# A change to a kernel

A Trainium2 kernel in raw Bass. Each change is traced through the code before it is run; then its result is given, and at the end why.

## The inputs

The reference program's inputs, by name, type and shape:

~~~text
L0_attn_x: float32 [4, 1024, 128]
L0_attn_Wq: float32 [128, 128]
L0_attn_bq: float32 [128]
L0_attn_Wk: float32 [128, 128]
L0_attn_bk: float32 [128]
L0_attn_Wv: float32 [128, 128]
L0_attn_bv: float32 [128]
L0_attn_Wo: float32 [128, 128]
L0_attn_bo: float32 [128]
L0_ffn_weight: float32 [128, 128]
L0_ffn_bias: float32 [128]
L0_ffn_delta_w: float32 [128, 4]
L0_ffn_delta_act: float32 [1]
~~~

## The kernel

This version passes the check below. Parts that the changes do not touch are left out, as marked.

~~~python
import math
from contextlib import ExitStack
import concourse.bass as bass
from concourse import mybir
F32 = mybir.dt.float32
BF16 = mybir.dt.bfloat16
I32 = mybir.dt.int32
ALU = mybir.AluOpType
ACT = mybir.ActivationFunctionType
AX = mybir.AxisListType
B, L, D = 4, 1024, 128
HEADS, HD = 16, 8
SLOTS = 4
HPS = HEADS // SLOTS
HALF = L // 2
KT = L // 128
HALVES = 2 * SLOTS
TOTAL_HALVES = B * HALVES
PAIRS = 16
TERMS = [(0, 0), (0, 1), (0, 2), (1, 0), (1, 1), (2, 0)]
PROD_ROWS = HD * len(TERMS)
BIAS_ROWS = 3
SHIFT_ROWS = 2
MAX_K = PROD_ROWS + BIAS_ROWS
EXP_K = MAX_K + SHIFT_ROWS
ODD = 64
VW = 32
BLK = 32
NBLK = D // BLK
FP4_MAX = 6.0
TINY = 1e-30
EPS = 1e-5
EXPONENT = 0x7F800000
ROUND = 1.5 * 2.0 ** 23 * 0.5
QSCALE = 1.0 / math.sqrt(HD)
V_TAIL = ["sums_inverted", "attended", "residual1", "stats1", "moments1", "normed1", "amax", "amax_kept", "power", "scale",
          "inverse", "factor", "clipped", "exponents", "rounder", "residual2", "stats2", "moments2", "normed2"]
G_TAIL = ["x_biased", "var1", "rstd1", "z", "normed1_biased", "rounded_up", "rounded", "quantised", "var2", "rstd2"]
def v_tail(tb, step):
    return tb * len(V_TAIL) + V_TAIL.index(step) + 1
def g_tail(tb, step):
    return tb * len(G_TAIL) + G_TAIL.index(step) + 1
def max_slot(k):
    return (2 * k + (k >= 8)) % 3
def exp_slot(k):
    return (2 * k + 1 + (k >= 8)) % 3
OTHER_SLOT = 16 % 3
def layer(nc, x, Wq, bq, Wk, bk, Wv, bv, Wo, bo, Wf, bf_, dw, da, key_rows, one_rows, ident_f, ident_b, out):
    q_rows = nc.dram_tensor("query_rows", (B, PROD_ROWS, HEADS, L), BF16, kind="Internal").ap()
    k_rows = nc.dram_tensor("key_rows_scratch", (B, PROD_ROWS, HEADS, L), BF16, kind="Internal").ap()
    shift_dram = nc.dram_tensor("shift_scratch", (TOTAL_HALVES, 32, 128), BF16, kind="Internal").ap()
    heads_dram = nc.dram_tensor("head_outputs", (B, SLOTS, 128, L), F32, kind="Internal").ap()
    ctx = ExitStack()
    with ctx:
        def sb(name, shape, dt=F32):
            return ctx.enter_context(nc.sbuf_tensor(name, shape, dt))
        def sem(name):
            return ctx.enter_context(nc.semaphore(name))
        q_stack = sb("q_stack", [128, SLOTS, HPS, L], BF16)
        k_stack = sb("k_stack", [128, SLOTS, HPS, HALF], BF16)
        v_stage = sb("v_stage", [128, SLOTS, KT, HPS, VW])
        probs = sb("probs", [128, PAIRS, 2, HALF])
        neg_max = sb("neg_max", [128, 2, 16])
        shift_parts = sb("shift_parts", [128, 32], BF16)
        shift_turned = sb("shift_turned", [128, 32], BF16)
        heads_sb = sb("heads_sb", [128, 2, HALF])
        x_in = sb("x_in", [128, KT, D])
        xT = sb("xT", [128, L])
        q_full = sb("q_full", [128, L])
        k_full = sb("k_full", [128, L])
        rest = sb("rest", [128, L])
# ... lines 72 to 74 left out
        numer = sb("numer", [128, L])
        denom = sb("denom", [128, L])
        x_res = sb("x_res", [128, KT, D])
        res = sb("res", [128, KT, D])
        stats = sb("stats", [128, KT, 6])
        moments = sb("moments", [128, KT, 2])
        var_eps = sb("var_eps", [128, KT])
        rstd = sb("rstd", [128, KT])
        normed = sb("normed", [128, KT, D])
        normed_b = sb("normed_b", [128, KT, D])
        amax = sb("amax", [128, KT * NBLK])
        power = sb("power", [128, KT * NBLK])
        scale = sb("scale", [128, KT * NBLK])
        inv = sb("inv", [128, KT * NBLK])
        z = sb("z", [128, KT, D])
        rounder = denom[:, :].rearrange("p (t d) -> p t d", t=KT)
        xq = sb("xq", [128, KT, D], BF16)
        xqT = sb("xqT", [128, L], BF16)
        w_in = res[:, 0:4, :]
        wT = sb("wT", [128, 4, D])
        wf, wf_z, wf_g, wfT = (normed[:, n, :] for n in range(4))
        wf_small = sb("wf_small", [128, 5, NBLK])
        wf_parts = sb("wf_parts", [128, 3, D], BF16)
        idf = sb("idf", [128, 128])
        idb = sb("idb", [128, 128], BF16)
        bias_cols = sb("bias_cols", [128, 3])
        bias_all = sb("bias_all", [128, 3, D])
# ... lines 102 to 107 left out
        psum = ctx.enter_context(nc.psum_tensor("psum", [128, 8, 512], F32))
        head_sum = psum[:, 6:8, :]
        def ring(s):
            return psum[:, 2 * s:2 * s + 2, :]
        w_loaded = sem("w_loaded")
        consts_loaded = sem("consts_loaded")
        x_loaded = sem("x_loaded")
        stack_loaded = [sem(f"stack_loaded{i}") for i in range(SLOTS)]
        stack_consts = sem("stack_consts")
        q_saved, k_saved = sem("q_saved"), sem("k_saved")
        shift_saved = sem("shift_saved")
        shift_loaded = [sem(f"shift_loaded{i}") for i in range(2)]
# ... lines 120 to 123 left out
        max_ready, max_taken = sem("max_ready"), sem("max_taken")
        scores_ready, probs_ready = sem("scores_ready"), sem("probs_ready")
# ... lines 126 to 128 left out
        xT_ready, xT_copied = sem("xT_ready"), sem("xT_copied")
        q_ready, q_copied, k_ready, k_copied = sem("q_ready"), sem("q_copied"), sem("k_ready"), sem("k_copied")
        v_ready, v_copied = sem("v_ready"), sem("v_copied")
        parts_v, parts_g = sem("parts_v"), sem("parts_g")
        tail_v, tail_g = sem("tail_v"), sem("tail_g")
        o_ready, xqT_ready, xqT_copied, f_ready = sem("o_ready"), sem("xqT_ready"), sem("xqT_copied"), sem("f_ready")
        prep_v, prep_w, prep_wf, prep_act = sem("prep_v"), sem("prep_w"), sem("prep_wf"), sem("prep_act")
        ones_set = sem("ones_set")
        W_LOADS, CONST_LOADS = 16 * 5, 16 * 9
        def has_max(h):
            return h + 2 < TOTAL_HALVES
        block = ctx.enter_context(nc.Block())
        @block.sync
        def _(sp):
            def load_x(nb):
                if not (isinstance(nb, int) and nb == 0):
                    sp.wait_ge(xT_ready, nb)
                sp.dma_start(x_in[:, :, :], x[nb, :, :].rearrange("(t p) d -> p t d", p=128)).then_inc(x_loaded, 16)
            def save_parts(nb, rows, parts, done, count):
                sp.wait_ge(parts_g, nb * 4 + count)
                for t, term in enumerate(TERMS):
                    part = term[0] if rows is q_rows else term[1]
                    sp.dma_start(rows[nb, HD * t:HD * (t + 1), :, :].rearrange("d h t -> h d t"),
                                 parts[:, part, :]).then_inc(done, 16)
            def load_stack(nb, slot):
                if not (isinstance(nb, int) and nb == 0):
                    sp.wait_ge(scores_ready, (nb - 1) * HALVES * PAIRS + (2 * slot + 2) * PAIRS)
                sp.wait_ge(q_saved, (nb + 1) * 16 * len(TERMS))
                sp.wait_ge(k_saved, (nb + 1) * 16 * len(TERMS))
                hs = slice(HPS * slot, HPS * (slot + 1))
                for n, row in enumerate((0, ODD)):
                    sp.dma_start(q_stack[row:row + PROD_ROWS, slot, :, :], q_rows[nb, :, hs, :])\
                      .then_inc(stack_loaded[slot], 16)
                    sp.dma_start(k_stack[row:row + PROD_ROWS, slot, :, :],
                                 k_rows[nb, :, hs, n * HALF:(n + 1) * HALF]).then_inc(stack_loaded[slot], 16)
            def place_shift(b, h):
                H = b * HALVES + h
                slot, qh = h // 2, h % 2
                sp.wait_ge(shift_trn, H + 1)
                sp.dma_start(shift_dram[H, :, :].rearrange("c (g r) -> g c r", g=4), shift_turned[:, :])\
                  .then_inc(shift_saved, 16)
                sp.wait_ge(shift_saved, 16 * (H + 1))
                src = shift_dram[H, :, :].rearrange("(s h t) q -> s h (t q)", s=2, h=HPS)
                for row in (MAX_K, ODD + MAX_K):
                    sp.dma_start(q_stack[row:row + SHIFT_ROWS, slot, :, qh * HALF:(qh + 1) * HALF], src)\
                      .then_inc(shift_loaded[h % 2], 16)
            def save_heads(b, h):
                sp.wait_ge(heads_copied, b * HALVES + h + 1)
                sp.dma_start(heads_dram[b, h // 2, :, (h % 2) * HALF:(h % 2 + 1) * HALF], heads_sb[:, h % 2, :])\
                  .then_inc(heads_saved[h % 2], 16)
            def load_residual(tb):
                if not (isinstance(tb, int) and tb == 0):
                    sp.wait_ge(max_taken, (tb + 1) * HALVES * PAIRS)
                sp.dma_start(x_res[:, :, :], x[tb, :, :].rearrange("(t p) d -> p t d", p=128))\
                  .then_inc(x_res_loaded, 16)
            def load_heads(tb):
                for p in range(2):
                    sp.wait_ge(heads_saved[p], 16 * SLOTS * (tb + 1))
                if not (isinstance(tb, int) and tb == 0):
                    sp.wait_ge(scores_ready, (tb + 1) * HALVES * PAIRS)
                rows = heads_dram[tb, :, :, :].rearrange("s (h r) t -> (s h) r t", r=VW)
                sp.dma_start(denom[:, :], rows[:, HD:2 * HD, :]).then_inc(heads_loaded, 16)
                sp.dma_start(numer[:, :], rows[:, 0:HD, :]).then_inc(heads_loaded, 16)
            def store_out(tb):
                sp.wait_ge(tail_v, v_tail(tb, "normed2"))
                sp.dma_start(out[tb, :, :].rearrange("(t p) d -> p t d", p=128), res[:, :, :])\
                  .then_inc(res_free, 16)
            load_x(0)
            sp.dma_start(idf[:, :], ident_f).then_inc(w_loaded, 16)
            for n, w in enumerate((Wq, Wk, Wv, Wo)):
                sp.dma_start(w_in[:, n, :], w).then_inc(w_loaded, 16)
            sp.dma_start(bias_cols[:, 0:1], bq.rearrange("(p o) -> p o", o=1)).then_inc(consts_loaded, 16)
            sp.dma_start(bias_cols[:, 1:2], bk.rearrange("(p o) -> p o", o=1)).then_inc(consts_loaded, 16)
            sp.dma_start(wf, Wf).then_inc(consts_loaded, 16)
            sp.dma_start(deltas[:, 0:NBLK], dw).then_inc(consts_loaded, 16)
            sp.dma_start(deltas[:, NBLK:NBLK + 1], da.partition_broadcast(128)).then_inc(consts_loaded, 16)
            for n, v in enumerate((bv, bo, bf_)):
                sp.dma_start(bias_all[:, n, :], v.partition_broadcast(128)).then_inc(consts_loaded, 16)
            sp.dma_start(idb[:, :], ident_b).then_inc(consts_loaded, 16)
            for n, row in enumerate((0, ODD)):
                sp.dma_start(q_stack[row + PROD_ROWS:row + MAX_K, :, :, :], one_rows).then_inc(stack_consts, 16)
                sp.dma_start(k_stack[row + PROD_ROWS:row + EXP_K, :, :, :],
                             key_rows[:, :, :, n * HALF:(n + 1) * HALF].rearrange("r s h t -> r (s h) t"))\
                  .then_inc(stack_consts, 16)
            save_parts(0, q_rows, q_parts, q_saved, 2)
            save_parts(0, k_rows, k_parts, k_saved, 4)
            for slot in range(SLOTS):
                load_stack(0, slot)
            place_shift(0, 0)
            def batch_row(b, first, last):
# ... lines 219 to 250 left out
            load_residual(B - 1)
            load_heads(B - 1)
            store_out(B - 1)
            sp.wait_ge(res_free, 16 * (B + 1))
        @block.tensor
        def _(pe):
            def scores_unit(dst, stat, mov, rows):
                for n, row in enumerate((0, ODD)):
                    mm = nc.tensor.matmul(dst[:, n, :], stat(row, row + rows), mov(row, row + rows),
                                          start=True, stop=True)
                return mm
            def max_unit(h, k, s):
                slot, head, qt = h // 2, k // 4, k % 4
                q0 = (h % 2) * HALF + qt * 128
                scores_unit(ring(s), lambda a, z: q_stack[a:z, slot, head, q0:q0 + 128],
                            lambda a, z: k_stack[a:z, slot, head, :], MAX_K).then_inc(max_ready, 1)
            def exp_unit(h, k, s):
                slot, qh, tp, head = h // 2, h % 2, k // 4, k % 4
                scores_unit(ring(s), lambda a, z: k_stack[a:z, slot, head, tp * 128:(tp + 1) * 128],
                            lambda a, z: q_stack[a:z, slot, head, qh * HALF:(qh + 1) * HALF], EXP_K)\
                    .then_inc(scores_ready, 1)
            def weigh_values(b, h, kt):
                H = b * HALVES + h
                slot = h // 2
                pe.wait_ge(probs_ready, H * PAIRS + 4 * (kt // 2) + 4)
                if kt == 0:
                    if h % 2 == 0:
                        pe.wait_ge(v_staged, b * SLOTS + slot + 1)
                    if not (isinstance(H, int) and H < 2):
                        pe.wait_ge(heads_copied, H - 1)
                for head in range(HPS):
                    mm = nc.tensor.matmul(head_sum[32 * head:32 * head + VW, h % 2, :],
                                          v_stage[:, slot, kt, head, :],
                                          probs[:, 4 * (kt // 2) + head, kt % 2, :],
                                          start=(kt == 0), stop=(kt == KT - 1))
                mm.then_inc(pv_done, 1)
            def turn_x(nb, s):
                pe.wait_ge(x_loaded, 16 * (nb + 1))
                for t in range(KT):
                    mm = nc.tensor.transpose(ring(s)[:, t // 4, (t % 4) * 128:(t % 4 + 1) * 128],
                                             x_in[:, t, :], idf[:, :])
                mm.then_inc(xT_ready, 1)
            def project(nb, s, w, ready):
                pe.wait_ge(xT_copied, nb + 1)
                for n in range(2):
                    mm = nc.tensor.matmul(ring(s)[:, n, :], wT[:, w, :], xT[:, n * 512:(n + 1) * 512],
                                          start=True, stop=True)
                mm.then_inc(ready, 1)
            def project_values(nb, s):
                pe.wait_ge(xT_copied, nb + 1)
                for t in range(KT):
                    mm = nc.tensor.matmul(ring(s)[:, t // 4, (t % 4) * 128:(t % 4 + 1) * 128],
                                          xT[:, t * 128:(t + 1) * 128], wT[:, 2, :], start=True, stop=True)
                mm.then_inc(v_ready, 1)
            def project_out(tb, s):
                pe.wait_ge(tail_v, v_tail(tb, "attended"))
                for t in range(KT):
                    mm = nc.tensor.matmul(ring(s)[:, t // 4, (t % 4) * 128:(t % 4 + 1) * 128],
                                          numer[:, t * 128:(t + 1) * 128], wT[:, 3, :], start=True, stop=True)
                mm.then_inc(o_ready, 1)
            def turn_quantised(tb, s):
                pe.wait_ge(tail_g, g_tail(tb, "quantised"))
                dst = ring(s)[:, 0, :].bitcast(BF16)
                for t in range(KT):
                    mm = nc.tensor.transpose(dst[:, t * 128:(t + 1) * 128], xq[:, t, :], idb[:, :])
                mm.then_inc(xqT_ready, 1)
            def linear(tb, s):
                pe.wait_ge(xqT_copied, tb + 1)
                for t in range(KT):
                    for n in range(3):
                        mm = nc.tensor.matmul(ring(s)[:, t // 4, (t % 4) * 128:(t % 4 + 1) * 128],
                                              xqT[:, t * 128:(t + 1) * 128], wf_parts[:, n, :],
                                              start=(n == 0), stop=(n == 2))
                mm.then_inc(f_ready, 1)
            pe.wait_ge(w_loaded, W_LOADS)
            turn_x(0, 0)
            for n in range(4):
                mm = nc.tensor.transpose(psum[:, 6, n * 128:(n + 1) * 128], w_in[:, n, :], idf[:, :])
            mm.then_inc(prep_w, 1)
            pe.wait_ge(prep_v, 1)
            project(0, 1, 0, q_ready)
            project(0, 2, 1, k_ready)
            project_values(0, 0)
            pe.wait_ge(prep_wf, 1)
            nc.tensor.transpose(psum[:, 7, 0:128], wf_z, idf[:, :]).then_inc(prep_w, 1)
            pe.wait_ge(stack_consts, 16 * 4)
            pe.wait_ge(stack_loaded[0], 16 * 4)
            for m in range(2 * PAIRS):
                if m == 0:
                    pe.wait_ge(v_copied, 1)
                elif m == 1:
                    pe.wait_ge(q_copied, 1)
                elif m == 2:
                    pe.wait_ge(k_copied, 1)
                else:
                    pe.wait_ge(max_taken, m - 2)
                max_unit(m // PAIRS, m % PAIRS, m % 3)
            def batch_row(b, first, last):
                nb, tb = b + 1, b - 1
                for h in range(HALVES):
                    H = b * HALVES + h
                    with_max = not last or h + 2 < HALVES
                    mb, mh = (b, h + 2) if h + 2 < HALVES else (nb, h + 2 - HALVES)
                    other = [not last, not last, not last, not first, not last, False, not first, not first][h]
                    for k in range(PAIRS):
                        g = H * PAIRS + k
                        if with_max:
                            if k == 0 and mh % 2 == 0:
                                pe.wait_ge(stack_loaded[mh // 2], (mb + 1) * 16 * 4)
                            if first and h == 0 and k < 2:
                                pe.wait_ge(max_taken, 2 * PAIRS - 1)
                            elif k == 8:
                                pe.wait_ge(max_taken, g + 2 * PAIRS)
                            else:
                                pe.wait_ge(probs_ready, g - 1)
                            if k == 9 and other:
                                wait_other(b, h)
                            max_unit(mh, k, max_slot(k))
                        if k == 0:
                            pe.wait_ge(shift_loaded[h % 2], 32 * ((b * HALVES + h) // 2 + 1)
                                       if isinstance(b, int) else 32 * (b * SLOTS + h // 2 + 1))
                        if k == 8:
                            pe.wait_ge(probs_ready, g)
                        elif with_max:
                            pe.wait_ge(max_taken, g + 2 * PAIRS)
                        else:
                            if k == 0:
                                pe.wait_ge(max_taken, TOTAL_HALVES * PAIRS)
                            pe.wait_ge(probs_ready, g - 2)
                            if k == 10 and other:
# ... lines 381 to 406 left out
            def wait_other(b, h):
                nb, tb = b + 1, b - 1
                if h == 0:
                    pe.wait_ge(xT_copied, nb + 1)
                if h == 1:
                    pe.wait_ge(q_copied, nb + 1)
                if h == 2:
                    pe.wait_ge(k_copied, nb + 1)
                if h == 3:
                    pe.wait_ge(tail_v, v_tail(tb, "residual1"))
                if h == 4:
                    pe.wait_ge(v_copied, nb + 1)
                if h == 6:
                    pe.wait_ge(xqT_copied, tb + 1)
                if h == 7:
                    pe.wait_ge(tail_v, v_tail(tb, "residual2"))
# ... lines 423 to 426 left out
            for kt in (KT - 2, KT - 1):
                weigh_values(B - 1, HALVES - 1, kt)
            pe.wait_ge(probs_ready, TOTAL_HALVES * PAIRS)
            project_out(B - 1, 0)
            turn_quantised(B - 1, 1)
            linear(B - 1, 2)
        @block.scalar
        def _(act):
            def flat(t):
                return t.rearrange("p a b -> p (a b)")
            def copy_xT(nb, s):
                act.wait_ge(xT_ready, nb + 1)
                if not (isinstance(nb, int) and nb == 0):
                    act.wait_ge(v_ready, nb)
                nc.scalar.activation(xT[:, :], flat(ring(s)), ACT.Identity).then_inc(xT_copied, 1)
            def copy_q(nb, s):
                act.wait_ge(q_ready, nb + 1)
                if not (isinstance(nb, int) and nb == 0):
                    act.wait_ge(parts_g, 4 * nb)
                nc.scalar.activation(q_full[:, :], flat(ring(s)), ACT.Identity,
                                     bias=bias_cols[:, 2:3], scale=QSCALE).then_inc(q_copied, 1)
            def copy_k(nb, s):
                act.wait_ge(k_ready, nb + 1)
                if not (isinstance(nb, int) and nb == 0):
                    act.wait_ge(parts_g, 4 * nb)
                nc.scalar.activation(k_full[:, :].rearrange("p (e t r) -> p e t r", e=2, r=128),
                                     flat(ring(s)).rearrange("p (t e r) -> p e t r", e=2, r=128),
                                     ACT.Identity, bias=bias_cols[:, 1:2]).then_inc(k_copied, 1)
            def copy_v(nb, s):
                act.wait_ge(v_ready, nb + 1)
                if not (isinstance(nb, int) and nb == 0):
                    act.wait_ge(v_staged, nb * SLOTS)
                nc.scalar.activation(flat(v_full[:, :, :]), flat(ring(s)), ACT.Identity).then_inc(v_copied, 1)
            def copy_xqT(tb, s):
                act.wait_ge(xqT_ready, tb + 1)
                nc.scalar.activation(xqT[:, :], ring(s)[:, 0, :].bitcast(BF16), ACT.Identity).then_inc(xqT_copied, 1)
            def copy_heads(b, h):
                H = b * HALVES + h
                act.wait_ge(pv_done, (H + 1) * KT)
                if not (isinstance(H, int) and H < 2):
                    act.wait_ge(heads_saved[h % 2], 16 * (b * SLOTS + h // 2))
                nc.scalar.activation(heads_sb[:, h % 2, :], head_sum[:, h % 2, :], ACT.Identity)\
                    .then_inc(heads_copied, 1)
            act.wait_ge(consts_loaded, CONST_LOADS)
            nc.scalar.activation(tanhs[:, :], deltas[:, :], ACT.Tanh, scale=4.0).then_inc(prep_act, 1)
            act.wait_ge(prep_act, 1)
            nc.scalar.activation(tweak[:, :], tanhs[:, :], ACT.Exp, scale=0.5 * math.log(2.0)).then_inc(prep_act, 1)
            nc.scalar.activation(bias_cols[:, 2:3], bias_cols[:, 0:1], ACT.Identity, scale=QSCALE)\
                .then_inc(prep_act, 1)
# ... lines 476 to 480 left out
            def batch_row(b, first, last):
                nb, tb = b + 1, b - 1
                for h in range(HALVES):
                    H = b * HALVES + h
                    for k in range(PAIRS):
                        act.wait_ge(scores_ready, H * PAIRS + k + 1)
                        if not (first and h == 0):
                            act.wait_ge(pv_done, (H - 1) * KT + 2 * (k // 4) + 2)
# ... lines 489 to 510 left out
            copy_xqT(B - 1, 1)
        @block.vector
        def _(dve):
            def flat(t):
                return t.rearrange("p a b -> p (a b)")
            def blocks(t):
                return t[:, :, :].rearrange("p t (n e) -> p (t n) e", e=BLK)
            def take_max(mb, mh, k, s):
                Hm = mb * HALVES + mh
                dve.wait_ge(max_ready, Hm * PAIRS + k + 1)
                if k == 0 and not (isinstance(Hm, int) and Hm < 2):
                    dve.wait_ge(shift_lo, Hm - 1)
                nc.vector.tensor_reduce(neg_max[:, mh % 2, k:k + 1], flat(ring(s)), op=ALU.max, axis=AX.X,
                                        negate=True).then_inc(max_taken, 1)
            def shift_high(b, h):
                H = b * HALVES + h
                dve.wait_ge(max_taken, (H + 1) * PAIRS)
                if not (isinstance(H, int) and H == 0):
                    dve.wait_ge(shift_trn, H)
                nc.vector.tensor_copy(shift_parts[:, 0:16], neg_max[:, h % 2, :]).then_inc(shift_hi, 1)
            def shift_turn(b, h):
                H = b * HALVES + h
                dve.wait_ge(shift_lo, H + 1)
                if not (isinstance(H, int) and H == 0):
                    dve.wait_ge(shift_saved, 16 * H)
                nc.vector.transpose(shift_turned[:, :], shift_parts[:, :]).then_inc(shift_trn, 1)
            def q_hi(nb):
                dve.wait_ge(q_copied, nb + 1)
                if not (isinstance(nb, int) and nb == 0):
                    dve.wait_ge(q_saved, nb * 16 * len(TERMS))
                nc.vector.tensor_copy(q_parts[:, 0, :], q_full[:, :]).then_inc(parts_v, 1)
            def q_mid(nb):
                dve.wait_ge(parts_g, 4 * nb + 1)
                nc.vector.tensor_copy(q_parts[:, 1, :], rest[:, :]).then_inc(parts_v, 1)
            def k_hi(nb):
                dve.wait_ge(k_copied, nb + 1)
                if not (isinstance(nb, int) and nb == 0):
                    dve.wait_ge(k_saved, nb * 16 * len(TERMS))
                nc.vector.tensor_copy(k_parts[:, 0, :], k_full[:, :]).then_inc(parts_v, 1)
            def k_mid(nb):
                dve.wait_ge(parts_g, 4 * nb + 3)
                nc.vector.tensor_copy(k_parts[:, 1, :], rest[:, :]).then_inc(parts_v, 1)
            def invert_sums(tb):
                dve.wait_ge(heads_loaded, 32 * (tb + 1))
                nc.vector.reciprocal(denom[:, :], denom[:, :]).then_inc(tail_v, 1)
            def attended(tb):
                dve.wait_ge(tail_v, v_tail(tb, "sums_inverted"))
                nc.vector.tensor_tensor(numer[:, :], numer[:, :], denom[:, :], ALU.mult).then_inc(tail_v, 1)
            def residual1(tb, s):
                dve.wait_ge(o_ready, tb + 1)
                dve.wait_ge(tail_g, g_tail(tb, "x_biased"))
                dve.wait_ge(res_free, 16 * (tb + 1))
                nc.vector.tensor_tensor(flat(res[:, :, :]), flat(ring(s)), flat(x_res[:, :, :]), ALU.add)\
                    .then_inc(tail_v, 1)
            def row_stats(tb, after, done):
                dve.wait_ge(tail_v, v_tail(tb, after))
                for t in range(KT):
                    last = nc.vector.bn_stats(stats[:, t, :], res[:, t, :])
                last.then_inc(tail_v, 1)
            def wait_stats(tb, which):
                dve.wait_ge(tail_v, v_tail(tb, which))
            def row_moments():
                for t in range(KT):
                    last = nc.vector.bn_aggr(moments[:, t, :], stats[:, t, :])
                last.then_inc(tail_v, 1)
            def normalise(tb, g_step, dst):
                dve.wait_ge(tail_g, g_tail(tb, g_step))
                for t in range(KT):
                    last = nc.vector.tensor_scalar(dst[:, t, :], res[:, t, :], moments[:, t, 0:1], rstd[:, t:t + 1],
                                                   ALU.subtract, ALU.mult)
                last.then_inc(tail_v, 1)
            def block_amax(tb):
                dve.wait_ge(tail_v, v_tail(tb, "normed1"))
                nc.vector.tensor_reduce(amax[:, :], blocks(normed), op=ALU.max, axis=AX.X,
                                        apply_absolute_value=True).then_inc(tail_v, 1)
            def amax_kept(tb):
                dve.wait_ge(tail_v, v_tail(tb, "amax"))
                nc.vector.tensor_scalar(amax[:, :], amax[:, :], TINY, None, ALU.max).then_inc(tail_v, 1)
            def block_power(tb):
                dve.wait_ge(tail_v, v_tail(tb, "amax_kept"))
                nc.vector.tensor_scalar(power[:, :].bitcast(I32), amax[:, :].bitcast(I32), EXPONENT, None,
                                        ALU.bitwise_and).then_inc(tail_v, 1)
            def block_scale(tb):
                dve.wait_ge(tail_v, v_tail(tb, "power"))
                nc.vector.tensor_scalar(scale[:, :], power[:, :], 0.25, None, ALU.mult).then_inc(tail_v, 1)
            def block_inverse(tb):
                dve.wait_ge(tail_v, v_tail(tb, "scale"))
                nc.vector.reciprocal(inv[:, :], scale[:, :]).then_inc(tail_v, 1)
            def block_factor(tb):
                dve.wait_ge(tail_v, v_tail(tb, "inverse"))
                nc.vector.tensor_scalar(inv[:, :], inv[:, :], inv_tweak[:, 0:1], None, ALU.mult).then_inc(tail_v, 1)
            def clip(tb):
                dve.wait_ge(tail_g, g_tail(tb, "z"))
                nc.vector.tensor_scalar(flat(z[:, :, :]), flat(z[:, :, :]), FP4_MAX, -FP4_MAX, ALU.min, ALU.max)\
                    .then_inc(tail_v, 1)
            def exponents(tb):
                dve.wait_ge(tail_v, v_tail(tb, "clipped"))
                nc.vector.tensor_scalar(flat(rounder[:, :, :]).bitcast(I32), flat(z[:, :, :]).bitcast(I32),
                                        EXPONENT, None, ALU.bitwise_and).then_inc(tail_v, 1)
            def make_rounder(tb):
                dve.wait_ge(tail_v, v_tail(tb, "exponents"))
                nc.vector.tensor_scalar(flat(rounder[:, :, :]), flat(rounder[:, :, :]), 1.0, ROUND, ALU.max, ALU.mult)\
                    .then_inc(tail_v, 1)
            def residual2(tb, s):
                dve.wait_ge(f_ready, tb + 1)
                dve.wait_ge(tail_g, g_tail(tb, "normed1_biased"))
                nc.vector.scalar_tensor_tensor(out=flat(res[:, :, :]), in0=flat(ring(s)),
                                               scalar=tweak[:, NBLK:NBLK + 1], in1=flat(normed_b[:, :, :]),
                                               op0=ALU.mult, op1=ALU.add).then_inc(tail_v, 1)
            done = [0]
            def chain(ins):
                done[0] += 1
                ins.then_inc(prep_v, 1)
                dve.wait_ge(prep_v, done[0])
            dve.wait_ge(prep_w, 1)
            chain(nc.vector.tensor_copy(flat(wT[:, :, :]), psum[:, 6, :]))
            nc.vector.memset(eps_t[:, :], EPS).then_inc(res_free, 16)
            nc.vector.memset(minus_half[:, :], -0.5)
            nc.vector.memset(v_stage[:, :, :, :, :].rearrange("p s t h c -> p (s t h) c")[:, :, HD:VW], 1.0)\
                .then_inc(ones_set, 1)
            q_hi(0)
            q_mid(0)
# ... lines 633 to 757 left out
            normalise(tb, "rstd2", res)
        @block.gpsimd
        def _(pool):
            def flat(t):
                return t.rearrange("p a b -> p (a b)")
            def blocks(t):
                return t[:, :, :].rearrange("p t (n e) -> p (t n) e", e=BLK)
            each = [128, KT * NBLK, BLK]
            def shift_low(b, h):
                H = b * HALVES + h
                pool.wait_ge(shift_hi, H + 1)
                nc.gpsimd.tensor_tensor(shift_parts[:, 16:32], neg_max[:, h % 2, :], shift_parts[:, 0:16],
                                        ALU.subtract).then_inc(shift_lo, 1)
            def q_rest(nb):
                pool.wait_ge(parts_v, 4 * nb + 1)
                if not (isinstance(nb, int) and nb == 0):
                    pool.wait_ge(parts_g, 4 * nb)
                nc.gpsimd.tensor_tensor(rest[:, :], q_full[:, :], q_parts[:, 0, :], ALU.subtract).then_inc(parts_g, 1)
            def q_lo(nb):
                pool.wait_ge(parts_v, 4 * nb + 2)
                nc.gpsimd.tensor_tensor(q_parts[:, 2, :], rest[:, :], q_parts[:, 1, :], ALU.subtract)\
                    .then_inc(parts_g, 1)
            def k_rest(nb):
                pool.wait_ge(parts_v, 4 * nb + 3)
                pool.wait_ge(parts_g, 4 * nb + 2)
                nc.gpsimd.tensor_tensor(rest[:, :], k_full[:, :], k_parts[:, 0, :], ALU.subtract).then_inc(parts_g, 1)
            def k_lo(nb):
                pool.wait_ge(parts_v, 4 * nb + 4)
                nc.gpsimd.tensor_tensor(k_parts[:, 2, :], rest[:, :], k_parts[:, 1, :], ALU.subtract)\
                    .then_inc(parts_g, 1)
            def stage_values(nb, slot):
                pool.wait_ge(v_copied, nb + 1)
                if not (isinstance(nb, int) and nb == 0):
                    pool.wait_ge(pv_done, (nb - 1) * HALVES * KT + (2 * slot + 2) * KT)
                cols = slice(slot * HPS * HD, (slot + 1) * HPS * HD)
                for t in range(KT):
                    last = nc.gpsimd.tensor_tensor(
                        v_stage[:, slot, t, :, 0:HD], v_full[:, t, cols].rearrange("p (h d) -> p h d", d=HD),
                        bias_all[:, 0, cols].rearrange("p (h d) -> p h d", d=HD), ALU.add)
                last.then_inc(v_staged, 1)
            def x_biased(tb):
                pool.wait_ge(x_res_loaded, 16 * (tb + 1))
                nc.gpsimd.tensor_tensor(x_res[:, :, :], x_res[:, :, :],
                                        bias_all[:, 1:2, :].broadcast_to([128, KT, D]), ALU.add).then_inc(tail_g, 1)
            def root(tb, v_step, g_step):
                pool.wait_ge(tail_v, v_tail(tb, v_step))
                nc.gpsimd.tensor_tensor(var_eps[:, :], moments[:, :, 1], eps_t[:, :], ALU.add).then_inc(tail_g, 1)
                pool.wait_ge(tail_g, g_tail(tb, g_step))
                nc.gpsimd.tensor_tensor(rstd[:, :], var_eps[:, :], minus_half[:, :], ALU.pow).then_inc(tail_g, 1)
            def make_z(tb):
                pool.wait_ge(tail_v, v_tail(tb, "factor"))
                nc.gpsimd.tensor_tensor(blocks(z), blocks(normed), inv[:, :].unsqueeze(2).broadcast_to(each),
                                        ALU.mult).then_inc(tail_g, 1)
            def normed1_biased(tb):
                nc.gpsimd.tensor_tensor(normed_b[:, :, :], normed[:, :, :],
                                        bias_all[:, 2:3, :].broadcast_to([128, KT, D]), ALU.add).then_inc(tail_g, 1)
            def round_up(tb):
                pool.wait_ge(tail_v, v_tail(tb, "rounder"))
                nc.gpsimd.tensor_tensor(flat(z[:, :, :]), flat(z[:, :, :]), flat(rounder[:, :, :]), ALU.add)\
                    .then_inc(tail_g, 1)
            def round_back(tb):
                pool.wait_ge(tail_g, g_tail(tb, "rounded_up"))
                nc.gpsimd.tensor_tensor(flat(z[:, :, :]), flat(z[:, :, :]), flat(rounder[:, :, :]), ALU.subtract)\
                    .then_inc(tail_g, 1)
            def quantised(tb):
                pool.wait_ge(tail_g, g_tail(tb, "rounded"))
                nc.gpsimd.tensor_tensor(blocks(xq), blocks(z), scale[:, :].unsqueeze(2).broadcast_to(each),
                                        ALU.mult).then_inc(tail_g, 1)
            q_rest(0)
            q_lo(0)
            k_rest(0)
            k_lo(0)
            pool.wait_ge(ones_set, 1)
            for slot in range(SLOTS):
                stage_values(0, slot)
# ... lines 833 to 879 left out
def kernel(L0_attn_x, L0_attn_Wq, L0_attn_bq, L0_attn_Wk, L0_attn_bk, L0_attn_Wv, L0_attn_bv, L0_attn_Wo,
# ... lines 881 to 883 left out
    import concourse.bacc as bacc
    from concourse.bass_utils import run_bass_kernel_spmd
    bf16 = ml_dtypes.bfloat16
    f32 = np.float32
    slopes = np.power(f32(2.0), np.linspace(-4.0, -0.3, HEADS).astype(f32)).astype(f32)
    bias = -(slopes[:, None] * np.arange(L, dtype=f32)[None, :]).astype(f32)
    bias = bias.reshape(HEADS, KT // 2, 2, 128).transpose(0, 2, 1, 3).reshape(HEADS, L)
    rows = []
    for _ in range(BIAS_ROWS):
        rows.append(bias.astype(bf16))
        bias = bias - rows[-1].astype(f32)
    rows += [np.ones((HEADS, L), bf16)] * SHIFT_ROWS
    key_rows = np.stack(rows).reshape(EXP_K - PROD_ROWS, SLOTS, HPS, L)
    one_rows = np.ones((BIAS_ROWS, SLOTS, HPS, L), bf16)
    arrays = {
        "x": L0_attn_x, "Wq": L0_attn_Wq, "bq": L0_attn_bq, "Wk": L0_attn_Wk, "bk": L0_attn_bk, "Wv": L0_attn_Wv,
        "bv": L0_attn_bv, "Wo": L0_attn_Wo, "bo": L0_attn_bo, "Wf": L0_ffn_weight, "bf": L0_ffn_bias,
        "dw": L0_ffn_delta_w, "da": L0_ffn_delta_act,
        "key_rows": key_rows, "one_rows": one_rows, "ident_f": np.eye(128, dtype=f32), "ident_b": np.eye(128, dtype=bf16),
    }
    arrays = {f"in_{k}": np.ascontiguousarray(v) for k, v in arrays.items()}
    nc = bacc.Bacc("TRN2", target_bir_lowering=False, num_devices=1)
    ins = [nc.dram_tensor(n, a.shape, mybir.dt.from_np(a.dtype), kind="ExternalInput").ap() for n, a in arrays.items()]
    out = nc.dram_tensor("out", (B, L, D), F32, kind="ExternalOutput").ap()
    layer(nc, *ins, out)
# ... lines 909 to 911 left out
~~~

## The check

Each version is built for the chip and then run in the instruction-level simulator with its race detector on. The run must end, and the outputs must be finite and agree with the reference within bounds. A version can fail by a data race, a semaphore race, a deadlock, NaN or inf, wrong values, a read of memory that it has not written, or a refusal by the build. The simulator fills memory that was never written with NaN and refuses most reads of bytes that still belong to an earlier tile.

## Change 1, to the kernel above

~~~diff
--- before.py
+++ after.py
@@ -21,9 +21,8 @@
 PROD_ROWS = HD * len(TERMS)
 BIAS_ROWS = 3
 SHIFT_ROWS = 2
-MAX_K = PROD_ROWS + BIAS_ROWS
-EXP_K = MAX_K + SHIFT_ROWS
-ODD = 64
+BIAS_END = PROD_ROWS + BIAS_ROWS
+MAX_K = 128 - SHIFT_ROWS
 VW = 32
 BLK = 32
 NBLK = D // BLK
@@ -45,7 +44,7 @@
 def exp_slot(k):
     return (2 * k + 1 + (k >= 8)) % 3
 OTHER_SLOT = 16 % 3
-def layer(nc, x, Wq, bq, Wk, bk, Wv, bv, Wo, bo, Wf, bf_, dw, da, key_rows, one_rows, ident_f, ident_b, out):
+def layer(nc, x, Wq, bq, Wk, bk, Wv, bv, Wo, bo, Wf, bf_, dw, da, bias_rows, one_rows, ident_f, ident_b, out):
     q_rows = nc.dram_tensor("query_rows", (B, PROD_ROWS, HEADS, L), BF16, kind="Internal").ap()
     k_rows = nc.dram_tensor("key_rows_scratch", (B, PROD_ROWS, HEADS, L), BF16, kind="Internal").ap()
     shift_dram = nc.dram_tensor("shift_scratch", (TOTAL_HALVES, 32, 128), BF16, kind="Internal").ap()
@@ -57,7 +56,7 @@
         def sem(name):
             return ctx.enter_context(nc.semaphore(name))
         q_stack = sb("q_stack", [128, SLOTS, HPS, L], BF16)
-        k_stack = sb("k_stack", [128, SLOTS, HPS, HALF], BF16)
+        k_stack = sb("k_stack", [128, SLOTS, HPS, L], BF16)
         v_stage = sb("v_stage", [128, SLOTS, KT, HPS, VW])
         probs = sb("probs", [128, PAIRS, 2, HALF])
         neg_max = sb("neg_max", [128, 2, 16])
@@ -80,19 +79,20 @@
         moments = sb("moments", [128, KT, 2])
         var_eps = sb("var_eps", [128, KT])
         rstd = sb("rstd", [128, KT])
-        normed = sb("normed", [128, KT, D])
-        normed_b = sb("normed_b", [128, KT, D])
+        normed = q_full[:, :].rearrange("p (t d) -> p t d", t=KT)
+        normed_b = x_res
         amax = sb("amax", [128, KT * NBLK])
         power = sb("power", [128, KT * NBLK])
         scale = sb("scale", [128, KT * NBLK])
         inv = sb("inv", [128, KT * NBLK])
-        z = sb("z", [128, KT, D])
+        z = x_in
         rounder = denom[:, :].rearrange("p (t d) -> p t d", t=KT)
-        xq = sb("xq", [128, KT, D], BF16)
-        xqT = sb("xqT", [128, L], BF16)
+        rest_b = rest[:, :].bitcast(BF16)
+        xq = rest_b[:, 0:L].rearrange("p (t d) -> p t d", t=KT)
+        xqT = rest_b[:, L:2 * L]
         w_in = res[:, 0:4, :]
         wT = sb("wT", [128, 4, D])
-        wf, wf_z, wf_g, wfT = (normed[:, n, :] for n in range(4))
+        wf, wf_z, wf_g, wfT = (numer[:, n * D:(n + 1) * D] for n in range(4))
         wf_small = sb("wf_small", [128, 5, NBLK])
         wf_parts = sb("wf_parts", [128, 3, D], BF16)
         idf = sb("idf", [128, 128])
@@ -133,7 +133,7 @@
         tail_v, tail_g = sem("tail_v"), sem("tail_g")
         o_ready, xqT_ready, xqT_copied, f_ready = sem("o_ready"), sem("xqT_ready"), sem("xqT_copied"), sem("f_ready")
         prep_v, prep_w, prep_wf, prep_act = sem("prep_v"), sem("prep_w"), sem("prep_wf"), sem("prep_act")
-        ones_set = sem("ones_set")
+        ones_set, zeros_set = sem("ones_set"), sem("zeros_set")
         W_LOADS, CONST_LOADS = 16 * 5, 16 * 9
         def has_max(h):
             return h + 2 < TOTAL_HALVES
@@ -141,8 +141,10 @@
         @block.sync
         def _(sp):
             def load_x(nb):
-                if not (isinstance(nb, int) and nb == 0):
-                    sp.wait_ge(xT_ready, nb)
+                if isinstance(nb, int) and nb == 1:
+                    sp.wait_ge(xT_ready, 1)
+                elif not (isinstance(nb, int) and nb == 0):
+                    sp.wait_ge(scores_ready, (nb - 1) * HALVES * PAIRS)
                 sp.dma_start(x_in[:, :, :], x[nb, :, :].rearrange("(t p) d -> p t d", p=128)).then_inc(x_loaded, 16)
             def save_parts(nb, rows, parts, done, count):
                 sp.wait_ge(parts_g, nb * 4 + count)
@@ -156,11 +158,8 @@
                 sp.wait_ge(q_saved, (nb + 1) * 16 * len(TERMS))
                 sp.wait_ge(k_saved, (nb + 1) * 16 * len(TERMS))
                 hs = slice(HPS * slot, HPS * (slot + 1))
-                for n, row in enumerate((0, ODD)):
-                    sp.dma_start(q_stack[row:row + PROD_ROWS, slot, :, :], q_rows[nb, :, hs, :])\
-                      .then_inc(stack_loaded[slot], 16)
-                    sp.dma_start(k_stack[row:row + PROD_ROWS, slot, :, :],
-                                 k_rows[nb, :, hs, n * HALF:(n + 1) * HALF]).then_inc(stack_loaded[slot], 16)
+                sp.dma_start(q_stack[0:PROD_ROWS, slot, :, :], q_rows[nb, :, hs, :]).then_inc(stack_loaded[slot], 16)
+                sp.dma_start(k_stack[0:PROD_ROWS, slot, :, :], k_rows[nb, :, hs, :]).then_inc(stack_loaded[slot], 16)
             def place_shift(b, h):
                 H = b * HALVES + h
                 slot, qh = h // 2, h % 2
@@ -169,16 +168,17 @@
                   .then_inc(shift_saved, 16)
                 sp.wait_ge(shift_saved, 16 * (H + 1))
                 src = shift_dram[H, :, :].rearrange("(s h t) q -> s h (t q)", s=2, h=HPS)
-                for row in (MAX_K, ODD + MAX_K):
-                    sp.dma_start(q_stack[row:row + SHIFT_ROWS, slot, :, qh * HALF:(qh + 1) * HALF], src)\
-                      .then_inc(shift_loaded[h % 2], 16)
+                sp.dma_start(q_stack[MAX_K:128, slot, :, qh * HALF:(qh + 1) * HALF], src)\
+                  .then_inc(shift_loaded[h % 2], 16)
             def save_heads(b, h):
                 sp.wait_ge(heads_copied, b * HALVES + h + 1)
                 sp.dma_start(heads_dram[b, h // 2, :, (h % 2) * HALF:(h % 2 + 1) * HALF], heads_sb[:, h % 2, :])\
                   .then_inc(heads_saved[h % 2], 16)
             def load_residual(tb):
-                if not (isinstance(tb, int) and tb == 0):
-                    sp.wait_ge(max_taken, (tb + 1) * HALVES * PAIRS)
+                if isinstance(tb, int) and tb > 0:
+                    sp.wait_ge(tail_v, v_tail(tb - 1, "residual2"))
+                elif not isinstance(tb, int):
+                    sp.wait_ge(max_taken, (tb + 1) * HALVES * PAIRS + 2 * PAIRS)
                 sp.dma_start(x_res[:, :, :], x[tb, :, :].rearrange("(t p) d -> p t d", p=128))\
                   .then_inc(x_res_loaded, 16)
             def load_heads(tb):
@@ -205,11 +205,10 @@
             for n, v in enumerate((bv, bo, bf_)):
                 sp.dma_start(bias_all[:, n, :], v.partition_broadcast(128)).then_inc(consts_loaded, 16)
             sp.dma_start(idb[:, :], ident_b).then_inc(consts_loaded, 16)
-            for n, row in enumerate((0, ODD)):
-                sp.dma_start(q_stack[row + PROD_ROWS:row + MAX_K, :, :, :], one_rows).then_inc(stack_consts, 16)
-                sp.dma_start(k_stack[row + PROD_ROWS:row + EXP_K, :, :, :],
-                             key_rows[:, :, :, n * HALF:(n + 1) * HALF].rearrange("r s h t -> r (s h) t"))\
-                  .then_inc(stack_consts, 16)
+            sp.wait_ge(zeros_set, 2)
+            sp.dma_start(q_stack[PROD_ROWS:BIAS_END, :, :, :], one_rows).then_inc(stack_consts, 16)
+            sp.dma_start(k_stack[PROD_ROWS:BIAS_END, :, :, :], bias_rows).then_inc(stack_consts, 16)
+            sp.dma_start(k_stack[MAX_K:128, :, :, :], one_rows[0:SHIFT_ROWS, :, :, :]).then_inc(stack_consts, 16)
             save_parts(0, q_rows, q_parts, q_saved, 2)
             save_parts(0, k_rows, k_parts, k_saved, 4)
             for slot in range(SLOTS):
@@ -254,21 +253,20 @@
             sp.wait_ge(res_free, 16 * (B + 1))
         @block.tensor
         def _(pe):
-            def scores_unit(dst, stat, mov, rows):
-                for n, row in enumerate((0, ODD)):
-                    mm = nc.tensor.matmul(dst[:, n, :], stat(row, row + rows), mov(row, row + rows),
-                                          start=True, stop=True)
-                return mm
             def max_unit(h, k, s):
                 slot, head, qt = h // 2, k // 4, k % 4
                 q0 = (h % 2) * HALF + qt * 128
-                scores_unit(ring(s), lambda a, z: q_stack[a:z, slot, head, q0:q0 + 128],
-                            lambda a, z: k_stack[a:z, slot, head, :], MAX_K).then_inc(max_ready, 1)
+                for n in range(2):
+                    mm = nc.tensor.matmul(ring(s)[:, n, :], q_stack[0:MAX_K, slot, head, q0:q0 + 128],
+                                          k_stack[0:MAX_K, slot, head, n * 512:(n + 1) * 512], start=True, stop=True)
+                mm.then_inc(max_ready, 1)
             def exp_unit(h, k, s):
                 slot, qh, tp, head = h // 2, h % 2, k // 4, k % 4
-                scores_unit(ring(s), lambda a, z: k_stack[a:z, slot, head, tp * 128:(tp + 1) * 128],
-                            lambda a, z: q_stack[a:z, slot, head, qh * HALF:(qh + 1) * HALF], EXP_K)\
-                    .then_inc(scores_ready, 1)
+                for n in range(2):
+                    kt = 2 * tp + n
+                    mm = nc.tensor.matmul(ring(s)[:, n, :], k_stack[:, slot, head, kt * 128:(kt + 1) * 128],
+                                          q_stack[:, slot, head, qh * HALF:(qh + 1) * HALF], start=True, stop=True)
+                mm.then_inc(scores_ready, 1)
             def weigh_values(b, h, kt):
                 H = b * HALVES + h
                 slot = h // 2
@@ -333,8 +331,8 @@
             project_values(0, 0)
             pe.wait_ge(prep_wf, 1)
             nc.tensor.transpose(psum[:, 7, 0:128], wf_z, idf[:, :]).then_inc(prep_w, 1)
-            pe.wait_ge(stack_consts, 16 * 4)
-            pe.wait_ge(stack_loaded[0], 16 * 4)
+            pe.wait_ge(stack_consts, 16 * 3)
+            pe.wait_ge(stack_loaded[0], 16 * 2)
             for m in range(2 * PAIRS):
                 if m == 0:
                     pe.wait_ge(v_copied, 1)
@@ -356,7 +354,7 @@
                         g = H * PAIRS + k
                         if with_max:
                             if k == 0 and mh % 2 == 0:
-                                pe.wait_ge(stack_loaded[mh // 2], (mb + 1) * 16 * 4)
+                                pe.wait_ge(stack_loaded[mh // 2], (mb + 1) * 16 * 2)
                             if first and h == 0 and k < 2:
                                 pe.wait_ge(max_taken, 2 * PAIRS - 1)
                             elif k == 8:
@@ -367,8 +365,7 @@
                                 wait_other(b, h)
                             max_unit(mh, k, max_slot(k))
                         if k == 0:
-                            pe.wait_ge(shift_loaded[h % 2], 32 * ((b * HALVES + h) // 2 + 1)
-                                       if isinstance(b, int) else 32 * (b * SLOTS + h // 2 + 1))
+                            pe.wait_ge(shift_loaded[h % 2], 16 * (b * SLOTS + h // 2 + 1))
                         if k == 8:
                             pe.wait_ge(probs_ready, g)
                         elif with_max:
@@ -449,9 +446,8 @@
                 act.wait_ge(k_ready, nb + 1)
                 if not (isinstance(nb, int) and nb == 0):
                     act.wait_ge(parts_g, 4 * nb)
-                nc.scalar.activation(k_full[:, :].rearrange("p (e t r) -> p e t r", e=2, r=128),
-                                     flat(ring(s)).rearrange("p (t e r) -> p e t r", e=2, r=128),
-                                     ACT.Identity, bias=bias_cols[:, 1:2]).then_inc(k_copied, 1)
+                nc.scalar.activation(k_full[:, :], flat(ring(s)), ACT.Identity, bias=bias_cols[:, 1:2])\
+                    .then_inc(k_copied, 1)
             def copy_v(nb, s):
                 act.wait_ge(v_ready, nb + 1)
                 if not (isinstance(nb, int) and nb == 0):
@@ -459,7 +455,7 @@
                 nc.scalar.activation(flat(v_full[:, :, :]), flat(ring(s)), ACT.Identity).then_inc(v_copied, 1)
             def copy_xqT(tb, s):
                 act.wait_ge(xqT_ready, tb + 1)
-                nc.scalar.activation(xqT[:, :], ring(s)[:, 0, :].bitcast(BF16), ACT.Identity).then_inc(xqT_copied, 1)
+                nc.scalar.activation(xqT, ring(s)[:, 0, :].bitcast(BF16), ACT.Identity).then_inc(xqT_copied, 1)
             def copy_heads(b, h):
                 H = b * HALVES + h
                 act.wait_ge(pv_done, (H + 1) * KT)
@@ -514,7 +510,7 @@
             def flat(t):
                 return t.rearrange("p a b -> p (a b)")
             def blocks(t):
-                return t[:, :, :].rearrange("p t (n e) -> p (t n) e", e=BLK)
+                return t.rearrange("p t (n e) -> p (t n) e", e=BLK)
             def take_max(mb, mh, k, s):
                 Hm = mb * HALVES + mh
                 dve.wait_ge(max_ready, Hm * PAIRS + k + 1)
@@ -622,6 +618,8 @@
                 done[0] += 1
                 ins.then_inc(prep_v, 1)
                 dve.wait_ge(prep_v, done[0])
+            nc.vector.memset(k_stack[:, :, :, :].rearrange("p s h t -> p (s h t)").bitcast(F32), 0.0)\
+                .then_inc(zeros_set, 1)
             dve.wait_ge(prep_w, 1)
             chain(nc.vector.tensor_copy(flat(wT[:, :, :]), psum[:, 6, :]))
             nc.vector.memset(eps_t[:, :], EPS).then_inc(res_free, 16)
@@ -761,7 +759,7 @@
             def flat(t):
                 return t.rearrange("p a b -> p (a b)")
             def blocks(t):
-                return t[:, :, :].rearrange("p t (n e) -> p (t n) e", e=BLK)
+                return t.rearrange("p t (n e) -> p (t n) e", e=BLK)
             each = [128, KT * NBLK, BLK]
             def shift_low(b, h):
                 H = b * HALVES + h
@@ -806,7 +804,7 @@
                 nc.gpsimd.tensor_tensor(rstd[:, :], var_eps[:, :], minus_half[:, :], ALU.pow).then_inc(tail_g, 1)
             def make_z(tb):
                 pool.wait_ge(tail_v, v_tail(tb, "factor"))
-                nc.gpsimd.tensor_tensor(blocks(z), blocks(normed), inv[:, :].unsqueeze(2).broadcast_to(each),
+                nc.gpsimd.tensor_tensor(blocks(z[:, :, :]), blocks(normed), inv[:, :].unsqueeze(2).broadcast_to(each),
                                         ALU.mult).then_inc(tail_g, 1)
             def normed1_biased(tb):
                 nc.gpsimd.tensor_tensor(normed_b[:, :, :], normed[:, :, :],
@@ -821,8 +819,10 @@
                     .then_inc(tail_g, 1)
             def quantised(tb):
                 pool.wait_ge(tail_g, g_tail(tb, "rounded"))
-                nc.gpsimd.tensor_tensor(blocks(xq), blocks(z), scale[:, :].unsqueeze(2).broadcast_to(each),
+                nc.gpsimd.tensor_tensor(blocks(xq), blocks(z[:, :, :]), scale[:, :].unsqueeze(2).broadcast_to(each),
                                         ALU.mult).then_inc(tail_g, 1)
+            nc.gpsimd.memset(q_stack[:, :, :, :].rearrange("p s h t -> p (s h t)").bitcast(F32), 0.0)\
+                .then_inc(zeros_set, 1)
             q_rest(0)
             q_lo(0)
             k_rest(0)
@@ -887,19 +887,17 @@
     f32 = np.float32
     slopes = np.power(f32(2.0), np.linspace(-4.0, -0.3, HEADS).astype(f32)).astype(f32)
     bias = -(slopes[:, None] * np.arange(L, dtype=f32)[None, :]).astype(f32)
-    bias = bias.reshape(HEADS, KT // 2, 2, 128).transpose(0, 2, 1, 3).reshape(HEADS, L)
     rows = []
     for _ in range(BIAS_ROWS):
         rows.append(bias.astype(bf16))
         bias = bias - rows[-1].astype(f32)
-    rows += [np.ones((HEADS, L), bf16)] * SHIFT_ROWS
-    key_rows = np.stack(rows).reshape(EXP_K - PROD_ROWS, SLOTS, HPS, L)
+    bias_rows = np.stack(rows).reshape(BIAS_ROWS, SLOTS, HPS, L)
     one_rows = np.ones((BIAS_ROWS, SLOTS, HPS, L), bf16)
     arrays = {
         "x": L0_attn_x, "Wq": L0_attn_Wq, "bq": L0_attn_bq, "Wk": L0_attn_Wk, "bk": L0_attn_bk, "Wv": L0_attn_Wv,
         "bv": L0_attn_bv, "Wo": L0_attn_Wo, "bo": L0_attn_bo, "Wf": L0_ffn_weight, "bf": L0_ffn_bias,
         "dw": L0_ffn_delta_w, "da": L0_ffn_delta_act,
-        "key_rows": key_rows, "one_rows": one_rows, "ident_f": np.eye(128, dtype=f32), "ident_b": np.eye(128, dtype=bf16),
+        "bias_rows": bias_rows, "one_rows": one_rows, "ident_f": np.eye(128, dtype=f32), "ident_b": np.eye(128, dtype=bf16),
     }
     arrays = {f"in_{k}": np.ascontiguousarray(v) for k, v in arrays.items()}
     nc = bacc.Bacc("TRN2", target_bir_lowering=False, num_devices=1)
~~~

### Trace

1. Diff in order.
 - Constants: `ODD`, `EXP_K` go; `BIAS_END` = 51, `MAX_K` = 126. `key_rows` becomes `bias_rows`.
 - `k_stack` grows to L columns.
 - Aliases: `normed`→`q_full`, `normed_b`→`x_res`, `z`→`x_in`, `xq`/`xqT`→halves of `rest`, `wf*`→`numer`.
 - `zeros_set` added.
 - New waits in `load_x` and `load_residual`.
 - `load_stack` has 2 DMAs, `place_shift` one into `q_stack`, stack constants 3.
 - `max_unit`, `exp_unit` use one stack; PE thresholds change.
 - `copy_k` is unpermuted, `copy_xqT` takes an AP, `blocks` drops an index, two memsets are added, the host bias is unpermuted.

2. Space. `k_stack` goes from 4·4·512·2 = 16384 to 32768 bytes per partition. Removed: three fp32 buffers of 4096 and two bf16 buffers of 2048, 16384 in all. Net change is 0.

3. Are all 128 stack rows written before PE reads them? Vector memsets k_stack and Pool memsets q_stack, each viewed as 8192 fp32 words, with no wait before them. SP holds on `zeros_set` ≥ 2, the full total, then writes rows 48:51 of both stacks and k rows 126:128. `load_stack` writes 0:48. q rows 126:128 come from `place_shift`. Rows 51:126 stay zero. PE waits `stack_consts` ≥ 48 (3 DMAs) and `stack_loaded[0]` ≥ 32 (2 DMAs), both full totals. Since SP issues the constants after the memsets complete, no memset can overwrite a load.

4. Arithmetic. `max_unit` contracts rows 0:126 and so excludes the shift. The product is 48 term rows plus 3 bias rows times ones; the zeros add nothing. `exp_unit` contracts 128 rows and adds ones times the two shift parts. Shapes: src is (2, 4, 512) and dst is q_stack[126:128, slot, 4 heads, 512]; they agree. All operands start at partition 0, with outputs of 512 fp32, one bank each.

5. Key order. Unit k=5: tp=1, head=1, n=0,1 give kt=2,3. `weigh_values` at kt=3 reads probs[4·1+head, 1], the same kt. `copy_k` and the host bias are both natural now, as are v tiles. The maximum over all 1024 keys does not depend on order.

6. Counts. `stack_loaded` at batch mb: 32·(mb+1) after 2 DMAs per batch. `shift_loaded[h%2]`: b=0,h=0 is 16; b=1,h=3 is 16·(4+1+1)=96, and parity 1 has had 4+2 = 6 DMAs; b=3,h=7 is 256 for 16 DMAs. Could DMA H+2 on one parity fill the count early? `place_shift(H+2)` sits behind shift_turn of H+2, which needs max units H+2, issued alongside half H; SP could issue it before the earlier DMA has landed only if those maxima were complete. PE places max k=0 of H+2 before its wait on half H, but k=1 onward after it, so DMA H has landed first. Closed.

7. `z` over `x_in`. Row b: `turn_x(b+1)` at h=0 reads x_in. `make_z(b-1)` needs `factor`, thus residual1, thus o_ready of project_out at h=3, later in PE order, where matmuls complete in order. So the write follows the read. The reload `load_x(nb)` for nb=2 waits scores_ready ≥ 128, for nb=3 ≥ 256. By the end of row 1, PE has waited at h=7 for residual2, after turn_quantised had waited for `quantised(0)`, the last reader of z. Thus load_x(3) at ≥ 256 is safe. Could this wait stall SP? It is satisfied at the start of row nb-1; the call position is in left-out lines.

8. `normed` over `q_full`. q_full readers are `q_hi` and `q_rest`. `q_mid` waits parts_g ≥ 4·nb+1, so Vector has seen q_rest finish. PE's h=1 wait on q_copied precedes project_out, so `normalise` comes after the ACT write. Next `copy_q` waits q_ready, from a projection in the following row, after PE waited for residual2, which waited for `normed1_biased`; make_z precedes that through Pool's chain. The last Pool reads are therefore complete. In-row order of q_mid against normalise on Vector is partly left out.

9. `normed_b` over `x_res`. Pool's write follows `normed1`, hence residual1, the last reader of the old x_res. Reload: integer tb waits `residual2` of tb-1 exactly. For symbolic tb=1 the wait is max_taken ≥ 256+32 = 288. Row 1 at h=7 waits residual2(0) at k=9, before max units (2,1) k=9..15, and number 288 is (2,1) k=15. So 288 implies residual2(0) is complete, and it is reached at the end of row 1, no cycle for a call in row 2.

10. `xq`, `xqT` over `rest`. rest is 4096 bytes; xq takes bytes 0:2048 and xqT 2048:4096, disjoint. Does the old content still have readers? `k_lo` waits parts_v 4·nb+4, so k_mid is done, and k_lo itself is on Pool, as is `quantised`. k comes at h=2 and turn_quantised at h=6; the order of k_lo before quantised in Pool's list is left out. Quantised's wait on tail_g `rounded`, a later Pool instruction, would cover k_lo's read; Pool cores work on their own partitions in both. copy_xqT waits PE's transpose, which waits quantised. Next `q_rest` follows q_hi, q_copied, q_ready, all after `linear` in PE order, the last reader of xqT.

11. `wf*` over `numer`. DMA writes wf first; the preparation chain is partly left out. `load_heads(0)` overwrites numer only after heads_saved ≥ 64 on both parities, meaning all of batch 0's heads. This is behind hundreds of Vector and Pool steps, since each half needs maxima and shifts. If preparation precedes take_max on Vector, its reads are complete.

12. AP legality. `blocks(xq)` merges t stride 128 with n stride 32·4, so the merge holds. `xq[:, t, :]`, `normed[:, t, :]` and `xqT` slices are AP indexing; `z` and `normed_b` are tensors and are indexed before flattening. fp32 memset has an aligned start.

13. Weighing. No printed line yields a fault. The riskiest new access is the reload of `x_res` while it serves as `normed_b`; the symbolic max_taken wait of step 9 and the exact residual2 wait close it. What remains is the position of calls in left-out lines, notably load_x and k_lo against quantised. The forecast is a pass.

Verdict before the run: it passes the check (chance of passing: 82 in 100).

### Result

The version passed the check.

## Why change 1 passed

A near version deadlocked:

~~~text
DeadlockException: Deadlock detected!
simulate(): machine quiescent with 53 timeline(s) still parked — deadlock:
  core 0 I-4686: parked on SemWait { wait: SyncWait { sync_type: semaphore, id: 138, ant_name: Some("tail_v"), wait_mode: sem_ge_imm, wait_value: Some(59), wait_reg: None }, receive_overhead_ns: 29 }
  core 0 I-541: parked on SemWait { wait: SyncWait { sync_type: semaphore, id: 119, ant_name: Some("max_taken"), wait_mode: sem_ge_imm, wait_value: Some(544), wait_reg: None }, receive_overhead_ns: 0 }
[cut]
~~~

From that version to this one:

~~~diff
--- before.py
+++ after.py
@@ -176,5 +176,7 @@
                   .then_inc(heads_saved[h % 2], 16)
             def load_residual(tb):
-                if not (isinstance(tb, int) and tb == 0):
+                if isinstance(tb, int) and tb > 0:
+                    sp.wait_ge(tail_v, v_tail(tb - 1, "residual2"))
+                elif not isinstance(tb, int):
                     sp.wait_ge(max_taken, (tb + 1) * HALVES * PAIRS + 2 * PAIRS)
                 sp.dma_start(x_res[:, :, :], x[tb, :, :].rearrange("(t p) d -> p t d", p=128))\
~~~

The easiest place to break was `load_residual`. `normed_b = x_res` makes the reload overwrite bytes that `residual2` of the previous batch reads, so it needs a later wait. A `max_taken` threshold can only go as far as the maxima the program produces: `TOTAL_HALVES * PAIRS` = 32·16 = 512.

The near version used `(tb + 1) * HALVES * PAIRS + 2 * PAIRS` for every `tb` but the integer 0. For `load_residual(B - 1)` that is 4·128 + 32 = 544. I-541 is parked on exactly `max_taken` 544. SP issues in order, so `load_heads(B - 1)` behind it never runs. `invert_sums` and `attended` then lack their input, and I-4686 is parked on `tail_v` 59 = 3·19 + 2, `v_tail(3, "attended")`, likely in `project_out(B - 1, 0)`.

This version takes the line `sp.wait_ge(tail_v, v_tail(tb - 1, "residual2"))`, for `tb` = 3 the value 2·19 + 16 = 54. It is reachable and names the last reader of `normed_b`. The symbolic branch keeps the old formula, where `tb` = 1 gives 288, below 512. The earlier kernel waited for 512 at most, reachable, with `normed_b` in its own buffer. The rule, that a wait above the total of all increments never ends, comes from the code's counts and the message.

The trace in hindsight. The forecast was right. Steps 9 and 13 decided it: step 13 put the risk at the `x_res` reload, and step 9 found the integer branch on `residual2` and recounted 288 as the last maximum of half 17, after the `residual2` wait. It did not compute the last call: 54 now, against the 544 that the near version could not reach out of 512. Steps 7, 8, 10 and 11 rested partly on left-out lines: the place of `load_x`, `q_mid` against `normalise`, `k_lo` against `quantised`, and the weight preparation in `numer`. The pass settles those doubts for the simulator's race detector, not for the chip, where this version was not run.

To carry over. When a buffer alias forces a later wait and the threshold gets an offset, compute it for the last batch and compare it with the total of increments; a wait on the last reader's own step stays reachable if that step depends neither on the load nor on anything else issued behind the wait on the same engine.
